# Rebalance of the MLP depthwise-convolution taps between TensorE and VectorE, with the VectorE interleave points derived from the tap order

A Trainium2 kernel in raw Bass, reviewed for correctness before it was run.

## The reference

~~~python
import numpy as np
import jax
import jax.numpy as jnp
def _softmax(x, axis=-1):
    return jax.nn.softmax(x, axis=axis)
def _gelu(x):
    return jax.nn.gelu(x, approximate=True)
def _silu(x):
    return jax.nn.silu(x)
def _sigmoid(x):
    return jax.nn.sigmoid(x)
def _layernorm(x, axis=-1, eps=1e-05):
    m = jnp.mean(x, axis=axis, keepdims=True)
    v = jnp.var(x, axis=axis, keepdims=True)
    return (x - m) / jnp.sqrt(v + eps)
def _scatter_add(tgt, idx, src, axis=0):
    return tgt.at[idx].add(src)
def _segment_sum(src, seg, n):
    return jax.ops.segment_sum(src, seg, n)
kernel_name = 'mk_conv_seq_d2_conv_nchw128_r4_f4dc82'
def setup_inputs(seed: int=0):
    np.random.seed(seed)
    _w = jnp.asarray
    def _rec_inputs():
        import jax
        import jax.numpy as jnp
        _gk = jax.random.key(seed)
        x = -0.0003929 + 0.9999 * jax.random.normal(jax.random.fold_in(_gk, 1), (32, 32, 16, 16), jnp.float32)
        return x
    x = _rec_inputs()
    def _L0_conv_setup():
        import jax, jax.numpy as jnp
        import numpy as np
        from jax import lax
        DIM = 32
        HEADS = 4
        MLP_RATIO = 4
        EPS = 1e-05
        def _conv(x, w, b, groups=1, pad=0):
            y = lax.conv_general_dilated(x, w, window_strides=(1, 1), padding=[(pad, pad), (pad, pad)], feature_group_count=groups, dimension_numbers=('NCHW', 'OIHW', 'NCHW'))
            return y + b[None, :, None, None]
        def _avg_pool_3s2p1(x):
            s = lax.reduce_window(x, 0.0, lax.add, (1, 1, 3, 3), (1, 1, 2, 2), [(0, 0), (0, 0), (1, 1), (1, 1)])
            return s / 9.0
        def _max_pool_2s2(x):
            return lax.reduce_window(x, -jnp.inf, lax.max, (1, 1, 2, 2), (1, 1, 2, 2), [(0, 0), (0, 0), (0, 0), (0, 0)])
        def _biasfree_ln(x, w):
            mu = jnp.mean(x, axis=1, keepdims=True)
            var = jnp.mean((x - mu) ** 2, axis=1, keepdims=True)
            return x / jnp.sqrt(var + EPS) * w[None, :, None, None]
        def _gelu(x):
            return jax.nn.gelu(x, approximate=False)
        def _elgca_attn(x, dw_w, dw_b, qkvl_w, qkvl_b):
            B, C, H, W = x.shape
            C2, C4 = (C // 2, C // 4)
            x1, x2 = (x[:, :C2], x[:, C2:])
            x1 = _gelu(_conv(x1, dw_w, dw_b, groups=C2, pad=1))
            x2 = _gelu(_conv(x2, qkvl_w, qkvl_b))
            x2 = x2.reshape(B, HEADS, C4, H, W)
            q = jnp.sum(x2[:, :HEADS - 3], axis=1)
            k = x2[:, HEADS - 3]
            v = x2[:, HEADS - 2].reshape(B, C4, H * W)
            lfeat = x2[:, HEADS - 1]
            qf = _avg_pool_3s2p1(q).reshape(B, C4, -1)
            kf = _max_pool_2s2(k).reshape(B, C4, -1)
            qk = jnp.einsum('bcn,bdn->bcd', qf, kf)
            attn = jnp.swapaxes(jax.nn.softmax(qk, axis=1), 1, 2)
            out = jnp.einsum('bcd,bdn->bcn', attn, v).reshape(B, C4, H, W)
            return jnp.concatenate([x1, lfeat, out], axis=1)
        def _elgca_mlp(x, fc1_w, fc1_b, pos_w, pos_b, fc2_w, fc2_b):
            h = _gelu(_conv(x, fc1_w, fc1_b))
            h = h + _gelu(_conv(h, pos_w, pos_b, groups=h.shape[1], pad=1))
            return _conv(h, fc2_w, fc2_b)
        key = jax.random.key(seed)
        ks = jax.random.split(key, 10)
        C = DIM
        C2, C4, CH = (C // 2, C // 4, C * MLP_RATIO)
        s = 0.05
        return {'x': jax.random.normal(ks[0], (32, C, 16, 16), dtype=jnp.float32), 'ln1_w': jnp.ones((C,), jnp.float32), 'ln2_w': jnp.ones((C,), jnp.float32), 'dw_w': jax.random.normal(ks[1], (C2, 1, 3, 3), jnp.float32) * s, 'dw_b': jnp.zeros((C2,), jnp.float32), 'qkvl_w': jax.random.normal(ks[2], (C4 * HEADS, C2, 1, 1), jnp.float32) * s, 'qkvl_b': jnp.zeros((C4 * HEADS,), jnp.float32), 'fc1_w': jax.random.normal(ks[3], (CH, C, 1, 1), jnp.float32) * s, 'fc1_b': jnp.zeros((CH,), jnp.float32), 'pos_w': jax.random.normal(ks[4], (CH, 1, 3, 3), jnp.float32) * s, 'pos_b': jnp.zeros((CH,), jnp.float32), 'fc2_w': jax.random.normal(ks[5], (C, CH, 1, 1), jnp.float32) * s, 'fc2_b': jnp.zeros((C,), jnp.float32)}
    _L0_conv_all = _L0_conv_setup()
    _L0_conv_in = {k: v for k, v in _L0_conv_all.items() if k in ('ln1_w', 'ln2_w', 'dw_w', 'dw_b', 'qkvl_w', 'qkvl_b', 'fc1_w', 'fc1_b', 'pos_w', 'pos_b', 'fc2_w', 'fc2_b')}
    del _L0_conv_all
    def _L1_conv_setup():
        import jax, jax.numpy as jnp
        import numpy as np
        B, C, H, W = (4, 32, 16, 16)
        key = jax.random.key(seed)
        ks = jax.random.split(key, 4)
        X = jax.random.normal(ks[0], (B, C, H, W), dtype=jnp.float32)
        Wq = jax.random.normal(ks[1], (C, C), dtype=jnp.float32) * 0.05
        Wk = jax.random.normal(ks[2], (C, C), dtype=jnp.float32) * 0.05
        Wv = jax.random.normal(ks[3], (C, C), dtype=jnp.float32) * 0.05
        bq = jnp.zeros((C,), dtype=jnp.float32)
        bk = jnp.zeros((C,), dtype=jnp.float32)
        bv = jnp.zeros((C,), dtype=jnp.float32)
        return {'X': X, 'Wq': Wq, 'bq': bq, 'Wk': Wk, 'bk': bk, 'Wv': Wv, 'bv': bv}
    _L1_conv_all = _L1_conv_setup()
    _L1_conv_in = {k: v for k, v in _L1_conv_all.items() if k in ('Wq', 'bq', 'Wk', 'bk', 'Wv', 'bv')}
    del _L1_conv_all
    return {'x': x, 'L0_conv_ln1_w': _L0_conv_in['ln1_w'], 'L0_conv_ln2_w': _L0_conv_in['ln2_w'], 'L0_conv_dw_w': _L0_conv_in['dw_w'], 'L0_conv_dw_b': _L0_conv_in['dw_b'], 'L0_conv_qkvl_w': _L0_conv_in['qkvl_w'], 'L0_conv_qkvl_b': _L0_conv_in['qkvl_b'], 'L0_conv_fc1_w': _L0_conv_in['fc1_w'], 'L0_conv_fc1_b': _L0_conv_in['fc1_b'], 'L0_conv_pos_w': _L0_conv_in['pos_w'], 'L0_conv_pos_b': _L0_conv_in['pos_b'], 'L0_conv_fc2_w': _L0_conv_in['fc2_w'], 'L0_conv_fc2_b': _L0_conv_in['fc2_b'], 'L1_conv_Wq': _L1_conv_in['Wq'], 'L1_conv_bq': _L1_conv_in['bq'], 'L1_conv_Wk': _L1_conv_in['Wk'], 'L1_conv_bk': _L1_conv_in['bk'], 'L1_conv_Wv': _L1_conv_in['Wv'], 'L1_conv_bv': _L1_conv_in['bv']}
def reference(x, L0_conv_ln1_w, L0_conv_ln2_w, L0_conv_dw_w, L0_conv_dw_b, L0_conv_qkvl_w, L0_conv_qkvl_b, L0_conv_fc1_w, L0_conv_fc1_b, L0_conv_pos_w, L0_conv_pos_b, L0_conv_fc2_w, L0_conv_fc2_b, L1_conv_Wq, L1_conv_bq, L1_conv_Wk, L1_conv_bk, L1_conv_Wv, L1_conv_bv):
    import jax
    import jax.numpy as jnp
    def _L0_conv_ref(x, ln1_w, ln2_w, dw_w, dw_b, qkvl_w, qkvl_b, fc1_w, fc1_b, pos_w, pos_b, fc2_w, fc2_b):
        import jax, jax.numpy as jnp
        import numpy as np
        from jax import lax
        DIM = 32
        HEADS = 4
        MLP_RATIO = 4
        EPS = 1e-05
        def _conv(x, w, b, groups=1, pad=0):
            y = lax.conv_general_dilated(x, w, window_strides=(1, 1), padding=[(pad, pad), (pad, pad)], feature_group_count=groups, dimension_numbers=('NCHW', 'OIHW', 'NCHW'))
            return y + b[None, :, None, None]
        def _avg_pool_3s2p1(x):
            s = lax.reduce_window(x, 0.0, lax.add, (1, 1, 3, 3), (1, 1, 2, 2), [(0, 0), (0, 0), (1, 1), (1, 1)])
            return s / 9.0
        def _max_pool_2s2(x):
            return lax.reduce_window(x, -jnp.inf, lax.max, (1, 1, 2, 2), (1, 1, 2, 2), [(0, 0), (0, 0), (0, 0), (0, 0)])
        def _biasfree_ln(x, w):
            mu = jnp.mean(x, axis=1, keepdims=True)
            var = jnp.mean((x - mu) ** 2, axis=1, keepdims=True)
            return x / jnp.sqrt(var + EPS) * w[None, :, None, None]
        def _gelu(x):
            return jax.nn.gelu(x, approximate=False)
        def _elgca_attn(x, dw_w, dw_b, qkvl_w, qkvl_b):
            B, C, H, W = x.shape
            C2, C4 = (C // 2, C // 4)
            x1, x2 = (x[:, :C2], x[:, C2:])
            x1 = _gelu(_conv(x1, dw_w, dw_b, groups=C2, pad=1))
            x2 = _gelu(_conv(x2, qkvl_w, qkvl_b))
            x2 = x2.reshape(B, HEADS, C4, H, W)
            q = jnp.sum(x2[:, :HEADS - 3], axis=1)
            k = x2[:, HEADS - 3]
            v = x2[:, HEADS - 2].reshape(B, C4, H * W)
            lfeat = x2[:, HEADS - 1]
            qf = _avg_pool_3s2p1(q).reshape(B, C4, -1)
            kf = _max_pool_2s2(k).reshape(B, C4, -1)
            qk = jnp.einsum('bcn,bdn->bcd', qf, kf)
            attn = jnp.swapaxes(jax.nn.softmax(qk, axis=1), 1, 2)
            out = jnp.einsum('bcd,bdn->bcn', attn, v).reshape(B, C4, H, W)
            return jnp.concatenate([x1, lfeat, out], axis=1)
        def _elgca_mlp(x, fc1_w, fc1_b, pos_w, pos_b, fc2_w, fc2_b):
            h = _gelu(_conv(x, fc1_w, fc1_b))
            h = h + _gelu(_conv(h, pos_w, pos_b, groups=h.shape[1], pad=1))
            return _conv(h, fc2_w, fc2_b)
        h = _biasfree_ln(x, ln1_w)
        h = _elgca_attn(h, dw_w, dw_b, qkvl_w, qkvl_b)
        out = h + x
        m = _biasfree_ln(out, ln2_w)
        m = _elgca_mlp(m, fc1_w, fc1_b, pos_w, pos_b, fc2_w, fc2_b)
        return out + m
    def _L1_conv_ref(X, Wq, bq, Wk, bk, Wv, bv):
        import jax, jax.numpy as jnp
        import numpy as np
        B, C, H, W = (4, 32, 16, 16)
        b, c, h, w = X.shape
        hw = h * w
        def proj(Wm, bias):
            y = jnp.einsum('bchw,oc->bohw', X, Wm) + bias[None, :, None, None]
            return y.reshape(b, c, hw).transpose(0, 2, 1)
        q = proj(Wq, bq)
        k = proj(Wk, bk)
        v = proj(Wv, bv)
        scores = jnp.einsum('bic,bjc->bij', q, k)
        a = jax.nn.softmax(scores, axis=1)
        x = jnp.einsum('bij,bjc->bic', a, v)
        x = x.transpose(0, 2, 1).reshape(b, c, h, w)
        return X + x
    def _gn(v, G=32, eps=1e-05):
        B_, C_, H_, W_ = v.shape
        g = v.reshape(B_, G, C_ // G, H_, W_)
        m = jnp.mean(g, axis=(2, 3, 4), keepdims=True)
        s = jnp.var(g, axis=(2, 3, 4), keepdims=True)
        return ((g - m) / jnp.sqrt(s + eps)).reshape(v.shape)
    def _ln_c(v, eps=1e-06):
        m = jnp.mean(v, axis=1, keepdims=True)
        s = jnp.var(v, axis=1, keepdims=True)
        return (v - m) / jnp.sqrt(s + eps)
    def _ln_t(v, eps=1e-05):
        m = jnp.mean(v, axis=-1, keepdims=True)
        s = jnp.var(v, axis=-1, keepdims=True)
        return (v - m) / jnp.sqrt(s + eps)
    def _to_tokens(v):
        B_, C_, H_, W_ = v.shape
        return v.reshape(B_, C_, H_ * W_).transpose(0, 2, 1)
    def _from_tokens(t, like):
        B_, C_, H_, W_ = like.shape
        return t.transpose(0, 2, 1).reshape(B_, C_, H_, W_)
    x = _L0_conv_ref(x, L0_conv_ln1_w, L0_conv_ln2_w, L0_conv_dw_w, L0_conv_dw_b, L0_conv_qkvl_w, L0_conv_qkvl_b, L0_conv_fc1_w, L0_conv_fc1_b, L0_conv_pos_w, L0_conv_pos_b, L0_conv_fc2_w, L0_conv_fc2_b)
    x = _L1_conv_ref(x, L1_conv_Wq, L1_conv_bq, L1_conv_Wk, L1_conv_bk, L1_conv_Wv, L1_conv_bv)
    return x
_drawn_inputs = setup_inputs
def setup_inputs(seed=0):
    import zlib
    import numpy as np
    out = dict(_drawn_inputs(seed))
    spreads = {'L0_conv_ln1_w': (1.0, 0.6),
     'L0_conv_ln2_w': (1.0, 0.6),
     'L0_conv_dw_b': (0.0, 0.1),
     'L0_conv_qkvl_b': (0.0, 0.407),
     'L0_conv_fc1_b': (0.0, 0.1),
     'L0_conv_pos_b': (0.0, 0.1),
     'L0_conv_fc2_b': (0.0, 0.1),
     'L1_conv_bq': (0.0, 0.8),
     'L1_conv_bk': (0.0, 0.427),
     'L1_conv_bv': (0.0, 0.1)}
    factors = {'L0_conv_pos_w': 8.0}
    for name, (base, spread) in spreads.items():
        noise = np.random.default_rng([zlib.crc32(name.encode()), seed]).standard_normal(out[name].shape)
        drawn = base * np.exp(spread * noise) if base else spread * noise
        out[name] = jnp.asarray(drawn.astype(out[name].dtype))
    for name, factor in factors.items():
        out[name] = (out[name] * factor).astype(out[name].dtype)
    return out
~~~

## The kernel before

This version passed the check below.

~~~python
from contextlib import ExitStack
import concourse.bass as bass
from concourse import mybir
ALU = mybir.AluOpType
ACT = mybir.ActivationFunctionType
F32 = mybir.dt.float32
AX_X = mybir.AxisListType.X
P = 128
C = 32
G = P // C
B = 32
SIDE = 16
NPIX = SIDE * SIDE
HALVES = 2
BH = B // G // HALVES
COLS = BH * NPIX
BANK = 512
NB = COLS // BANK
C2, C4 = C // 2, C // 4
HID = 128
ROW = SIDE + 1
PROWS = (SIDE + 2) * BH + 1
PADDED = PROWS * ROW
INNER = BH * ROW + 1
ROWS = SIDE * BH
PAIRS = BH // 2
CLASSES = 4
POOLED = NPIX // 4
UNITS = BH * G
TILES = HALVES * G
BATCH_ORDER = [0, 2, 1, 3]
LN_EPS = 1e-5
TAPS = [(dy, dx) for dy in (-1, 0, 1) for dx in (-1, 0, 1)]
CENTRE = 4
ATTN_TAP_ORDER = [4, 0, 1, 2, 3, 5, 6, 7, 8]
ATTN_PE_TAPS = 4
ATTN_DVE_TAPS = len(ATTN_TAP_ORDER) - ATTN_PE_TAPS
ATTN_STEPS = NB * ATTN_PE_TAPS
MLP_PE_TAPS = [3, 3, 3, 3, 3, 3, 3, 4]
def mlp_tap_order():
    order, tail = [], []
    for i in range(TILES):
        own = [(i, tap) for tap in range(MLP_PE_TAPS[i], 9)]
        lead = own[:len(own) // 2]
        for j in range(max(len(tail), len(lead))):
            order += tail[j:j + 1] + lead[j:j + 1]
        tail = own[len(own) // 2:]
    return order + tail
TAP_ORDER = mlp_tap_order()
DVE_AT = {"m1": 4, "X0": 31, "keys0": 33, "values0": 35}
TAPS_AFTER_UNIT = [0, 0, 1, 1, 1, 1, 1, 1, 1, 1, 1, 1, 0, 0, 0, 0]
CONV7_AT = (3, 6)
EXP_PARTS = [range(0, 3), range(3, 9), range(9, UNITS)]
AV_LAG = 9
TAPS_DONE = {at: n + 1 for n, at in enumerate(TAP_ORDER)}
def columns(sizes):
    at, out = 0, {}
    for name, n in sizes:
        out[name] = (at, at + n)
        at += n
    return out, at
FIRST_COLS, FIRST_N = columns([("centre", P), ("ident", P), ("mean", P), ("ln1_w", 1), ("ln2_w", 1)])
SECOND_COLS, SECOND_N = columns([
    ("attn_w", 9), ("attn_b", 1), ("qk_w", 2 * G * C4),
    ("qk_brow", 2 * G * C4), ("ones", P), ("pool", CLASSES * P), ("keep", P), ("is_v", 1),
    ("attn_taps", ATTN_PE_TAPS * P),
])
THIRD_COLS, THIRD_N = columns([
    ("fc1_w", G * HID), ("fc1_b", 1), ("mlp_taps", P * 9), ("pos_w", 9), ("pos_b", 1),
    ("fc2_w", C), ("fc2_b", 1), ("wq", P), ("wk", P), ("wv", P), ("bq", 1), ("bk", 1), ("bv", P),
    ("minus_own", G),
])
def build(nc, x_in, first_in, second_in, third_in, out):
    with ExitStack() as ctx:
        def sb(name, shape):
            return ctx.enter_context(nc.sbuf_tensor(name, shape, F32))
        def sem(name):
            return ctx.enter_context(nc.semaphore(name))
        def half_sems(name):
            return [sem(f"{name}{H}") for H in range(HALVES)]
        ps = ctx.enter_context(nc.psum_tensor("ps", [P, 8, BANK], F32))
        x = sb("x", [P, HALVES, COLS])
        first = sb("first", [P, FIRST_N])
        second = sb("second", [P, SECOND_N])
        third = sb("third", [P, THIRD_N])
        padded = sb("padded", [P, HALVES * (1 + G), PADDED])
        acc = sb("acc", [P, TILES, COLS])
        eps_col = sb("eps_col", [P, 1])
        qk_tok = sb("qk_tok", [P, HALVES, PAIRS * CLASSES * 2 * G * C4])
        kf = sb("kf", [P, HALVES, PAIRS, P])
        qf = sb("qf", [P, HALVES, PAIRS, G * C4])
        att = sb("att", [P, HALVES, BH, C4])
        att_max = sb("att_max", [P, HALVES, BH])
        att_sum = sb("att_sum", [P, HALVES, BH])
        att_inv = sb("att_inv", [P, HALVES, BH])
        att_blocks = sb("att_blocks", [P, HALVES, BH, P])
        mix_w = sb("mix_w", [P, HALVES, BH, P])
        res1 = sb("res1", [P, HALVES, COLS])
        skip = sb("skip", [P, HALVES, COLS])
        m = sb("m", [P, HALVES, COLS])
        X = sb("X", [P, HALVES, COLS])
        v_tok = sb("v_tok", [P, HALVES * BH, 2, G, C])
        prob = sb("prob", [P, 2, G, 2, NPIX])
        k_bias = sb("k_bias", [P, G])
        smin = sb("smin", [P, HALVES * UNITS, 2])
        psum_row = sb("psum_row", [P, HALVES * BH, 2, G])
        inv_row = sb("inv_row", [P, HALVES * BH, 2, G])
        y_out = sb("y_out", [P, HALVES * BH, NPIX])
        def attn_acc(H):
            return acc[:, G * H, :]
        def squares(H):
            return acc[:, G * H + 1, :]
        def rstd(H):
            return acc[:, G * H + 2, :]
        def norm_parity(H):
            return acc[:, G * H + 3, :].rearrange("p (k n) -> p k n", k=CLASSES)
        def k_split(H):
            lo = HALVES + G * H
            return padded[:, lo:lo + G, :].rearrange("p n c -> p (n c)")[:, 0:G * COLS].rearrange(
                "p (g c) -> p g c", g=G)
        def c1(name):
            return first[:, FIRST_COLS[name][0]:FIRST_COLS[name][1]]
        def c2(name):
            return second[:, SECOND_COLS[name][0]:SECOND_COLS[name][1]]
        def c3(name):
            return third[:, THIRD_COLS[name][0]:THIRD_COLS[name][1]]
        def big(H):
            return ps[:, 4 * H:4 * H + NB, :]
        def conv_banks(H):
            return ps[:, 4 * H + NB:4 * H + 2 * NB, :]
        def small(H, which):
            return ps[:, 4 * H + NB + which, :]
        def flat(banks):
            return banks.rearrange("p n c -> p (n c)")
        def tap_view(buf, tap, bank=None):
            dy, dx = TAPS[tap]
            off = INNER + dy * BH * ROW + dx
            n = ROWS if bank is None else ROWS // NB
            off += 0 if bank is None else bank * n * ROW
            return padded[:, buf, off:off + n * ROW].rearrange("p (r s) -> p r s", s=ROW)[:, :, 0:SIDE]
        def rows(ap):
            return ap.rearrange("p (r s) -> p r s", s=SIDE)
        def by_batch(ap):
            return ap.rearrange("p (y b s) -> p b y s", b=BH, s=SIDE)
        def score_bank(H, u):
            return u % 3 if H == 0 else (4, 5, 6, 0, 1, 2)[u % 6]
        SCORES_AHEAD = (3, 6)
        def av_bank(H, b):
            return 3 if H == 0 else (7, 3)[b % 2]
        x_loaded = half_sems("x_loaded")
        first_loaded, second_loaded, third_loaded = sem("first_loaded"), sem("second_loaded"), sem("third_loaded")
        eps_set, attn_border_zeroed, kf_zeroed, blocks_zeroed, mlp_border_zeroed = (
            sem("eps_set"), sem("attn_border_zeroed"), sem("kf_zeroed"), sem("blocks_zeroed"),
            sem("mlp_border_zeroed"))
        centred, squared, var_ready, log_ready, rstd_ready, normed = (
            half_sems("centred"), half_sems("squared"), half_sems("var_ready"), half_sems("log_ready"),
            half_sems("rstd_ready"), half_sems("normed"))
        parity_split, qk_proj, qk_gelu, k_pooled, q_pooled, q_scaled = (
            half_sems("parity_split"), half_sems("qk_proj"), half_sems("qk_gelu"), half_sems("k_pooled"),
            half_sems("q_pooled"), half_sems("q_scaled"))
        att_scores, att_exp_in, att_exp, att_placed, att_turned, mix_ready = (
            half_sems("att_scores"), half_sems("att_exp_in"), half_sems("att_exp"), half_sems("att_placed"),
            half_sems("att_turned"), half_sems("mix_ready"))
        attn_conv_pe, attn_gelu, mixed, res1_ready = (
            half_sems("attn_conv_pe"), half_sems("attn_gelu"), half_sems("mixed"), half_sems("res1_ready"))
        attn_sum, skip_ready = half_sems("attn_sum"), half_sems("skip_ready")
        fc1_done, hid_gelu, conv_pe, conv_sum, conv_gelu = (
            sem("fc1_done"), sem("hid_gelu"), sem("conv_pe"), sem("conv_sum"), sem("conv_gelu"))
        fc2_done, X_ready = half_sems("fc2_done"), half_sems("X_ready")
        q_proj, q_ready, k_proj, k_low_ready, k_ready, v_proj, v_ready = (
            half_sems("q_proj"), half_sems("q_ready"), half_sems("k_proj"), half_sems("k_low_ready"),
            half_sems("k_ready"), half_sems("v_proj"), half_sems("v_ready"))
        k_bias_ready = sem("k_bias_ready")
        scores_done, min_ready, exp_done, v_scaled, av_done, y_ready, stored = (
            sem("scores_done"), sem("min_ready"), sem("exp_done"), sem("v_scaled"), sem("av_done"),
            sem("y_ready"), sem("stored"))
        dve_chain = sem("dve_chain")
        block = ctx.enter_context(nc.Block())
        @block.sync
        def _(sp):
            for H in range(HALVES):
                sp.dma_start(x[:, H, :], x_in[:, H * COLS:(H + 1) * COLS]).then_inc(x_loaded[H], 16)
            sp.dma_start(second[:, :], second_in).then_inc(second_loaded, 16)
            sp.dma_start(third[:, :], third_in).then_inc(third_loaded, 16)
            for beta in range(HALVES * BH):
                sp.wait_ge(y_ready, beta + 1)
                sp.dma_start(out[:, beta * NPIX:(beta + 1) * NPIX], y_out[:, beta, :]).then_inc(stored, 16)
            sp.wait_ge(stored, 16 * HALVES * BH)
        @block.gpsimd
        def _(pool):
            def zero_border(lo, hi, zeroed):
                tiles = padded[:, lo:hi, :]
                last_rows = (PROWS - 1 - BH) * ROW
                pool.memset(tiles[:, :, 0:BH * ROW], 0.0).then_inc(zeroed, 1)
                pool.memset(tiles[:, :, last_rows:PADDED], 0.0).then_inc(zeroed, 1)
                pool.memset(tiles[:, :, BH * ROW:last_rows].rearrange("p n (r s) -> p n r s", s=ROW)[:, :, :, 0:1],
                            0.0).then_inc(zeroed, 1)
            pool.memset(eps_col[:, :], LN_EPS).then_inc(eps_set, 1)
            zero_border(0, HALVES, attn_border_zeroed)
            pool.memset(kf[:, :, :, :], 0.0).then_inc(kf_zeroed, 1)
            pool.memset(att_blocks[:, :, :, :], 0.0).then_inc(blocks_zeroed, 1)
            zero_border(HALVES, HALVES + TILES, mlp_border_zeroed)
            pool.wait_ge(third_loaded, 16)
            for H in range(HALVES):
                pool.wait_ge(res1_ready[H], 1)
                pool.tensor_scalar(skip[:, H, :].rearrange("p (b y s) -> p b y s", b=BH, s=SIDE),
                                   by_batch(res1[:, H, :]), c3("fc2_b"), None, ALU.add).then_inc(skip_ready[H], 1)
        @block.tensor
        def _(pe):
            def centre(ln, H, src):
                for n in range(NB):
                    last = pe.matmul(big(H)[:, n, :], c1("centre"), src[:, H, n * BANK:(n + 1) * BANK],
                                     start=True, stop=True)
                last.then_inc(centred[H], 1)
            def variance(ln, H):
                pe.wait_ge(squared[H], ln + 1)
                for n in range(NB):
                    last = pe.matmul(big(H)[:, n, :], c1("mean"), squares(H)[:, n * BANK:(n + 1) * BANK],
                                     start=True, stop=True)
                last.then_inc(var_ready[H], 1)
            def qk(H):
                pe.wait_ge(parity_split[H], 1)
                pe.matmul(small(H, 0), c2("ones")[0:1, :],
                          c2("qk_brow")[0:1, :].unsqueeze(1).to_broadcast([1, PAIRS * CLASSES, 2 * G * C4]),
                          start=True, stop=False)
                for pair in range(PAIRS):
                    for cl in range(CLASSES):
                        at = (pair * CLASSES + cl) * 2 * G * C4
                        last = pe.matmul(small(H, 0)[:, at:at + 2 * G * C4],
                                         norm_parity(H)[:, cl, pair * P:(pair + 1) * P],
                                         c2("qk_w"), start=False, stop=(pair, cl) == (PAIRS - 1, CLASSES - 1))
                last.then_inc(qk_proj[H], 1)
            def attn_conv(H, first_step, last_step):
                pe.wait_ge(normed[H], 1)
                for step in range(first_step, last_step):
                    n, i = step // ATTN_PE_TAPS, step % ATTN_PE_TAPS
                    last = pe.matmul(big(H)[:, n, :], c2("attn_taps")[:, i * P:(i + 1) * P],
                                     tap_view(H, ATTN_TAP_ORDER[i], n), start=i == 0, stop=i == ATTN_PE_TAPS - 1)
                if last_step == ATTN_STEPS:
                    last.then_inc(attn_conv_pe[H], 1)
            def pool_queries(H):
                pe.wait_ge(qk_gelu[H], 1)
                q_cols = qk_tok[:, H, :].rearrange("p (a k w d) -> p a k w d", a=PAIRS, k=CLASSES, w=2)
                for cl in range(CLASSES):
                    last = pe.matmul(small(H, 1)[:, 64:64 + PAIRS * G * C4], c2("pool")[:, cl * P:(cl + 1) * P],
                                     q_cols[:, :, cl, 0, :], start=cl == 0, stop=cl == CLASSES - 1)
                last.then_inc(q_pooled[H], 1)
            def channel_scores(H):
                pe.wait_ge(k_pooled[H], 1)
                pe.wait_ge(q_scaled[H], 1)
                for b in BATCH_ORDER:
                    pair, half = b // 2, b % 2
                    lo = POOLED * half
                    last = pe.matmul(small(H, half)[:, 128 + pair * G * C4:128 + (pair + 1) * G * C4],
                                     kf[lo:lo + POOLED, H, pair, :], qf[lo:lo + POOLED, H, pair, :],
                                     start=True, stop=True)
                last.then_inc(att_scores[H], 1)
            def turn(H):
                pe.wait_ge(att_placed[H], 1)
                for b in range(BH):
                    last = pe.transpose(small(H, 0)[:, b * P:(b + 1) * P], att_blocks[:, H, b, :], c1("ident"))
                last.then_inc(att_turned[H], 1)
            def mix(H):
                pe.wait_ge(mix_ready[H], 1)
                pe.wait_ge(attn_gelu[H], 1)
                for s, b in enumerate(BATCH_ORDER):
                    at = b * NPIX
                    last = pe.matmul(big(H)[:, at // BANK, at % BANK:at % BANK + NPIX], mix_w[:, H, s, :],
                                     by_batch(attn_acc(H))[:, b, :, :], start=True, stop=True)
                last.then_inc(mixed[H], 1)
            def centre2(H):
                pe.wait_ge(res1_ready[H], 1)
                centre(1, H, res1)
            def fc1(i):
                H, g = i // G, i % G
                if g == 0:
                    pe.wait_ge(normed[H], 2)
                else:
                    pe.wait_ge(hid_gelu, i)
                w = c3("fc1_w")[:, g * HID:(g + 1) * HID]
                for n in range(NB):
                    last = pe.matmul(big(H)[:, n, :], w, m[:, H, n * BANK:(n + 1) * BANK], start=True, stop=True)
                last.then_inc(fc1_done, 1)
            def conv(i, banks=range(NB)):
                H, g = i // G, i % G
                pe.wait_ge(hid_gelu, i + 1)
                if g >= 1:
                    pe.wait_ge(conv_sum, TAPS_DONE[i - 1, MLP_PE_TAPS[i - 1]])
                for n in banks:
                    for tap in range(MLP_PE_TAPS[i]):
                        last = pe.matmul(conv_banks(H)[:, n, :], c3("mlp_taps")[:, tap * P:(tap + 1) * P],
                                         tap_view(HALVES + i, tap, n), start=tap == 0,
                                         stop=tap == MLP_PE_TAPS[i] - 1)
                if banks[-1] == NB - 1:
                    last.then_inc(conv_pe, 1)
            def fc2(H):
                pe.wait_ge(conv_gelu, G * (H + 1))
                for n in range(NB):
                    for part in range(2):
                        for g in range(G):
                            i = G * H + g
                            h = padded[:, HALVES + i, INNER:INNER + ROWS * ROW].rearrange(
                                "p (y b s) -> p b y s", b=BH, s=ROW)[:, :, :, 0:SIDE]
                            rhs = (h, by_batch(acc[:, i, :]))[part][:, 2 * n:2 * n + 2, :, :]
                            last = pe.matmul(big(H)[C * g:C * (g + 1), n, :], c3("fc2_w"), rhs,
                                             start=part == 0, stop=part == 1)
                last.then_inc(fc2_done[H], 1)
            def channel_proj(name, done, H, banks):
                for n in range(NB):
                    last = pe.matmul(banks[:, n, :], c3(name), X[:, H, n * BANK:(n + 1) * BANK],
                                     start=True, stop=True)
                last.then_inc(done[H], 1)
            def queries_and_keys(H):
                pe.wait_ge(X_ready[H], 1)
                channel_proj("wq", q_proj, H, big(H))
                channel_proj("wk", k_proj, H, conv_banks(H))
            def values(H):
                if H == 0:
                    pe.wait_ge(q_ready[0], 1)
                else:
                    pe.wait_ge(exp_done, UNITS)
                for b in range(BH):
                    for jt in range(2):
                        at = (2 * b + jt) * P
                        last = pe.matmul(ps[:, at // BANK, at % BANK:at % BANK + P],
                                         X[:, H, at:at + P], c3("wv"),
                                         start=True, stop=True)
                last.then_inc(v_proj[H], 1)
            def scores(H, u):
                b, g = u // G, u % G
                ahead = SCORES_AHEAD[H]
                if u == 0:
                    pe.wait_ge(q_ready[H], 1)
                    pe.wait_ge(k_ready[H], 1)
                    if H == 0:
                        pe.wait_ge(v_ready[0], 1)
                if H == 1 and u == 3:
                    pe.wait_ge(v_ready[1], 1)
                if u >= ahead:
                    pe.wait_ge(exp_done, UNITS * H + u - ahead + 1)
                for jt in range(2):
                    at = b * NPIX + jt * P
                    last = pe.matmul(ps[:, score_bank(H, u), jt * NPIX:(jt + 1) * NPIX],
                                     k_split(H)[:, g, at:at + P], m[:, H, b * NPIX:(b + 1) * NPIX],
                                     start=True, stop=True)
                last.then_inc(scores_done, 1)
            def weighted_values(H, b):
                beta = BH * H + b
                pe.wait_ge(v_scaled, beta + 1)
                if beta > 0 and (H, b) != (1, 0):
                    pe.wait_ge(y_ready, beta if H == 0 else max(BH, beta - 1))
                for jt in range(2):
                    for g in range(G):
                        last = pe.matmul(ps[C * g:C * (g + 1), av_bank(H, b), 0:NPIX], v_tok[:, beta, jt, g, :],
                                         prob[:, beta % 2, g, jt, :], start=jt == 0, stop=jt == 1)
                last.then_inc(av_done, 1)
            pe.wait_ge(first_loaded, 16)
            for H in range(HALVES):
                pe.wait_ge(x_loaded[H], 16)
                centre(0, H, x)
                variance(0, H)
            pe.wait_ge(second_loaded, 16)
            pe.wait_ge(attn_border_zeroed, 3)
            attn_conv(0, 0, 2)
            qk(0)
            attn_conv(0, 2, 4)
            pool_queries(0)
            attn_conv(0, 4, 5)
            pe.wait_ge(kf_zeroed, 1)
            channel_scores(0)
            attn_conv(0, 5, ATTN_STEPS)
            qk(1)
            pe.wait_ge(blocks_zeroed, 1)
            turn(0)
            attn_conv(1, 0, 2)
            pool_queries(1)
            attn_conv(1, 2, 3)
            mix(0)
            attn_conv(1, 3, 6)
            channel_scores(1)
            centre2(0)
            attn_conv(1, 6, ATTN_STEPS)
            variance(1, 0)
            turn(1)
            pe.wait_ge(third_loaded, 16)
            pe.wait_ge(mlp_border_zeroed, 3)
            mix(1)
            fc1(0)
            centre2(1)
            conv(0)
            variance(1, 1)
            fc1(1)
            fc1(2)
            conv(1)
            fc1(3)
            conv(2)
            fc1(4)
            conv(3)
            fc1(5)
            conv(4)
            fc1(6)
            conv(5)
            fc2(0)
            queries_and_keys(0)
            conv(6, range(0, 1))
            values(0)
            conv(6, range(1, NB))
            fc1(7)
            for u in range(UNITS):
                scores(0, u)
                if u == CONV7_AT[0]:
                    conv(7, range(0, 1))
                if u == CONV7_AT[1]:
                    conv(7, range(1, NB))
                if u >= 6 and u % G == 2:
                    weighted_values(0, (u - 6) // G)
            weighted_values(0, BH - 1)
            fc2(1)
            queries_and_keys(1)
            values(1)
            for u in range(UNITS):
                scores(1, u)
                if u >= AV_LAG and (u - AV_LAG) % G == 0:
                    weighted_values(1, (u - AV_LAG) // G)
            for b in range((UNITS - 1 - AV_LAG) // G + 1, BH):
                weighted_values(1, b)
        @block.scalar
        def _(act):
            def square(ln, H):
                act.wait_ge(centred[H], ln + 1)
                act.activation(squares(H), flat(big(H)), ACT.Square).then_inc(squared[H], 1)
            def inverse_root(ln, H):
                act.wait_ge(var_ready[H], ln + 1)
                act.activation(rstd(H), flat(big(H)), ACT.Ln, bias=eps_col[:, :]).then_inc(log_ready[H], 1)
                act.wait_ge(log_ready[H], ln + 1)
                act.activation(rstd(H), rstd(H), ACT.Exp, scale=-0.5).then_inc(rstd_ready[H], 1)
            def split_parities(H):
                act.wait_ge(normed[H], 1)
                whole = padded[:, H, INNER:INNER + ROWS * ROW].rearrange("p (y b s) -> p b y s", b=BH, s=ROW)
                for cl in range(CLASSES):
                    last = act.activation(
                        norm_parity(H)[:, cl, :].rearrange("p (b i j) -> p b i j", b=BH, j=SIDE // 2),
                        whole[:, :, cl // 2::2, cl % 2:SIDE:2], ACT.Copy)
                last.then_inc(parity_split[H], 1)
            def qk_act(H):
                act.wait_ge(qk_proj[H], 1)
                act.activation(qk_tok[:, H, :], small(H, 0), ACT.Gelu).then_inc(qk_gelu[H], 1)
            def scale_queries(H):
                act.wait_ge(q_pooled[H], 1)
                act.activation(qf[:, H, :, :].rearrange("p a d -> p (a d)"),
                               small(H, 1)[:, 64:64 + PAIRS * G * C4], ACT.Copy, scale=1.0 / 9.0
                               ).then_inc(q_scaled[H], 1)
            def channel_exp(H):
                act.wait_ge(att_exp_in[H], 1)
                act.activation(att[:, H, :, :], att[:, H, :, :], ACT.Exp).then_inc(att_exp[H], 1)
            def attn_act(H):
                act.wait_ge(second_loaded, 16)
                act.wait_ge(attn_sum[H], ATTN_DVE_TAPS + 1)
                act.activation(attn_acc(H), attn_acc(H), ACT.Gelu, bias=c2("attn_b")).then_inc(attn_gelu[H], 1)
            def hidden(i):
                act.wait_ge(fc1_done, i + 1)
                act.activation(tap_view(HALVES + i, CENTRE), rows(flat(big(i // G))),
                               ACT.Gelu, bias=c3("fc1_b")).then_inc(hid_gelu, 1)
            def conv_act(i):
                act.wait_ge(conv_sum, TAPS_DONE[i, 8])
                act.activation(acc[:, i, :], acc[:, i, :], ACT.Gelu, bias=c3("pos_b")).then_inc(conv_gelu, 1)
            def queries(H):
                act.wait_ge(q_proj[H], 1)
                act.activation(m[:, H, :], flat(big(H)), ACT.Identity, bias=c3("bq")).then_inc(q_ready[H], 1)
            def high_keys(H):
                act.wait_ge(k_bias_ready, 1)
                act.wait_ge(k_low_ready[H], 1)
                for g in range(2, G):
                    last = act.activation(k_split(H)[:, g, :], flat(conv_banks(H)),
                                          ACT.Identity, scale=c3("minus_own")[:, g:g + 1], bias=k_bias[:, g:g + 1])
                last.then_inc(k_ready[H], 1)
            def pixel_exp(H, units):
                for u in units:
                    b, g = u // G, u % G
                    beta, unit = BH * H + b, UNITS * H + u
                    act.wait_ge(min_ready, unit + 1)
                    if g == 0 and beta >= 2:
                        act.wait_ge(av_done, beta - 1)
                    for jt in range(2):
                        last = act.activation(prob[:, beta % 2, g, jt, :],
                                              ps[:, score_bank(H, u), jt * NPIX:(jt + 1) * NPIX],
                                              ACT.Exp, scale=-1.0, bias=smin[:, unit, jt:jt + 1],
                                              accum_out=psum_row[:, beta, jt, g:g + 1])
                    last.then_inc(exp_done, 1)
            act.dma_start(first[:, :], first_in).then_inc(first_loaded, 16)
            act.preload_act_table_set("natural_log_exp_and_others")
            act.wait_ge(eps_set, 1)
            square(0, 0)
            inverse_root(0, 0)
            square(0, 1)
            split_parities(0)
            inverse_root(0, 1)
            split_parities(1)
            act.preload_act_table_set("gelu_and_others")
            qk_act(0)
            scale_queries(0)
            act.preload_act_table_set("natural_log_exp_and_others")
            channel_exp(0)
            act.preload_act_table_set("gelu_and_others")
            qk_act(1)
            attn_act(0)
            scale_queries(1)
            act.preload_act_table_set("natural_log_exp_and_others")
            channel_exp(1)
            square(1, 0)
            inverse_root(1, 0)
            act.preload_act_table_set("gelu_and_others")
            attn_act(1)
            act.wait_ge(third_loaded, 16)
            hidden(0)
            square(1, 1)
            act.preload_act_table_set("natural_log_exp_and_others")
            inverse_root(1, 1)
            act.preload_act_table_set("gelu_and_others")
            hidden(1)
            hidden(2)
            conv_act(0)
            hidden(3)
            hidden(4)
            conv_act(1)
            hidden(5)
            conv_act(2)
            hidden(6)
            conv_act(3)
            queries(0)
            high_keys(0)
            hidden(7)
            for i, units in enumerate(EXP_PARTS):
                conv_act(G + i)
                act.preload_act_table_set("natural_log_exp_and_others")
                pixel_exp(0, units)
                act.preload_act_table_set("gelu_and_others")
            conv_act(TILES - 1)
            act.preload_act_table_set("natural_log_exp_and_others")
            queries(1)
            high_keys(1)
            pixel_exp(1, range(UNITS))
        @block.vector
        def _(dve):
            count = [0]
            def link(ins):
                count[0] += 1
                ins.then_inc(dve_chain, 1)
                dve.wait_ge(dve_chain, count[0])
            def attn_taps(H, js):
                for j in js:
                    tap = ATTN_TAP_ORDER[ATTN_PE_TAPS + j]
                    w = c2("attn_w")[:, tap:tap + 1]
                    if j == 0:
                        dve.wait_ge(normed[H], 1)
                        dve.tensor_scalar(rows(attn_acc(H)), tap_view(H, tap), w, None, ALU.mult
                                          ).then_inc(attn_sum[H], 1)
                    else:
                        dve.wait_ge(attn_sum[H], j)
                        dve.scalar_tensor_tensor(out=rows(attn_acc(H)), in0=tap_view(H, tap), scalar=w,
                                                 in1=rows(attn_acc(H)), op0=ALU.mult, op1=ALU.add
                                                 ).then_inc(attn_sum[H], 1)
            def add_pe_taps(H):
                dve.wait_ge(attn_conv_pe[H], 1)
                dve.wait_ge(attn_sum[H], ATTN_DVE_TAPS)
                dve.tensor_tensor(attn_acc(H), attn_acc(H), flat(big(H)), ALU.add).then_inc(attn_sum[H], 1)
            def pool_keys(H):
                dve.wait_ge(qk_gelu[H], 1)
                k_cols = qk_tok[:, H, :].rearrange("p (a k w g d) -> p a w g d k", a=PAIRS, k=CLASSES, w=2, g=G)
                for pair in range(PAIRS):
                    ins = dve.tensor_reduce(
                        kf[:, H, pair, :].rearrange("p (g s) -> p g s", g=G)[:, :, C - C4:C],
                        k_cols[:, pair, 1, :, :, :], AX_X, ALU.max)
                ins.then_inc(k_pooled[H], 1)
            def softmax_in(H):
                dve.wait_ge(att_scores[H], 1)
                blocks = conv_banks(H)[:, :, 128:128 + PAIRS * G * C4].rearrange(
                    "p h (a g d) -> p h a g d", a=PAIRS, g=G)
                for g in range(G):
                    ins = dve.tensor_copy(
                        att[C * g:C * (g + 1), H, :, :].rearrange("p (h a) d -> p h a d", h=2),
                        blocks[C * g:C * (g + 1), :, :, g, :])
                link(ins)
                link(dve.tensor_reduce(att_max[:, H, :], att[:, H, :, :], AX_X, ALU.max))
                dve.tensor_tensor(att[:, H, :, :], att[:, H, :, :],
                                  att_max[:, H, :].unsqueeze(2).to_broadcast([P, BH, C4]), ALU.subtract
                                  ).then_inc(att_exp_in[H], 1)
            def softmax_out(H):
                dve.wait_ge(att_exp[H], 1)
                link(dve.tensor_reduce(att_sum[:, H, :], att[:, H, :, :], AX_X, ALU.add))
                link(dve.reciprocal(att_inv[:, H, :], att_sum[:, H, :]))
                link(dve.tensor_scalar(att_inv[:, H, :], att_inv[:, H, :], c2("is_v"), None, ALU.mult))
                for g in range(G):
                    sl = slice(C * g, C * (g + 1))
                    ins = dve.tensor_tensor(att_blocks[sl, H, :, C * (g + 1) - C4:C * (g + 1)], att[sl, H, :, :],
                                            att_inv[sl, H, :].unsqueeze(2).to_broadcast([C, BH, C4]), ALU.mult)
                ins.then_inc(att_placed[H], 1)
            def mix_weights(H):
                dve.wait_ge(att_turned[H], 1)
                dve.tensor_tensor(mix_w[:, H, :, :], small(H, 0).rearrange("p (b c) -> p b c", b=BH),
                                  c2("keep").unsqueeze(1).to_broadcast([P, BH, P]), ALU.add
                                  ).then_inc(mix_ready[H], 1)
            def residual(H):
                dve.wait_ge(mixed[H], 1)
                dve.tensor_tensor(by_batch(res1[:, H, :]),
                                  big(H).rearrange("p n (b y s) -> p (n b) y s", y=SIDE, s=SIDE),
                                  by_batch(x[:, H, :]), ALU.add).then_inc(res1_ready[H], 1)
            def normalise(H):
                dve.wait_ge(rstd_ready[H], 2)
                dve.wait_ge(res1_ready[H], 1)
                dve.scalar_tensor_tensor(out=m[:, H, :], in0=res1[:, H, :], scalar=c1("ln2_w"),
                                         in1=rstd(H), op0=ALU.mult, op1=ALU.mult).then_inc(normed[H], 1)
            def conv_taps(first_step, last_step):
                for i, tap in TAP_ORDER[first_step:last_step]:
                    if tap == MLP_PE_TAPS[i]:
                        dve.wait_ge(conv_pe, i + 1)
                        so_far = flat(conv_banks(i // G))
                    else:
                        dve.wait_ge(conv_sum, TAPS_DONE[i, tap - 1])
                        so_far = acc[:, i, :]
                    dve.scalar_tensor_tensor(out=rows(acc[:, i, :]), in0=tap_view(HALVES + i, tap),
                                             scalar=c3("pos_w")[:, tap:tap + 1], in1=rows(so_far),
                                             op0=ALU.mult, op1=ALU.add).then_inc(conv_sum, 1)
            def finish_block(H):
                dve.wait_ge(fc2_done[H], 1)
                dve.wait_ge(skip_ready[H], 1)
                dve.tensor_tensor(X[:, H, :], flat(big(H)), skip[:, H, :], ALU.add).then_inc(X_ready[H], 1)
            def keys(H):
                dve.wait_ge(k_proj[H], 1)
                for g in range(2):
                    ins = dve.tensor_scalar(k_split(H)[:, g, :], flat(conv_banks(H)),
                                            c3("bk"), c3("minus_own")[:, g:g + 1], ALU.add, ALU.mult)
                ins.then_inc(k_low_ready[H], 1)
            def values(H):
                dve.wait_ge(v_proj[H], 1)
                dve.tensor_tensor(v_tok[:, H * BH:(H + 1) * BH, :, :, :].rearrange("p b j g c -> p (b j) (g c)"),
                                  ps[:, 0:NB, :].rearrange("p n (t c) -> p (n t) c", c=P),
                                  c3("bv").unsqueeze(1).to_broadcast([P, 2 * BH, P]), ALU.add
                                  ).then_inc(v_ready[H], 1)
            def minima(H, u):
                unit = UNITS * H + u
                dve.wait_ge(scores_done, unit + 1)
                dve.tensor_reduce(smin[:, unit, :],
                                  ps[:, score_bank(H, u), :].rearrange("p (t i) -> p t i", t=2),
                                  AX_X, ALU.min).then_inc(min_ready, 1)
            def scale_values(H, b):
                beta = BH * H + b
                dve.wait_ge(exp_done, G * (beta + 1))
                dve.wait_ge(v_ready[H], 1)
                link(dve.reciprocal(inv_row[:, beta, :, :], psum_row[:, beta, :, :]))
                v = v_tok[:, beta, :, :, :].rearrange("p j g c -> p (j g) c")
                dve.tensor_tensor(v, v, inv_row[:, beta, :, :].rearrange("p j g -> p (j g)").unsqueeze(2)
                                  .to_broadcast([P, 2 * G, C]), ALU.mult).then_inc(v_scaled, 1)
            def finish(H, b):
                beta = BH * H + b
                dve.wait_ge(av_done, beta + 1)
                dve.tensor_tensor(y_out[:, beta, :], ps[:, av_bank(H, b), 0:NPIX],
                                  X[:, H, b * NPIX:(b + 1) * NPIX], ALU.add).then_inc(y_ready, 1)
            def normalise_input(H):
                dve.wait_ge(x_loaded[H], 16)
                dve.wait_ge(first_loaded, 16)
                dve.wait_ge(rstd_ready[H], 1)
                dve.scalar_tensor_tensor(out=tap_view(H, CENTRE), in0=rows(x[:, H, :]), scalar=c1("ln1_w"),
                                         in1=rows(rstd(H)), op0=ALU.mult, op1=ALU.mult
                                         ).then_inc(normed[H], 1)
            normalise_input(0)
            dve.wait_ge(second_loaded, 16)
            dve.wait_ge(attn_border_zeroed, 3)
            attn_taps(0, range(0, 2))
            normalise_input(1)
            attn_taps(0, range(2, ATTN_DVE_TAPS))
            dve.wait_ge(kf_zeroed, 1)
            pool_keys(0)
            attn_taps(1, range(0, 1))
            softmax_in(0)
            attn_taps(1, range(1, 2))
            dve.wait_ge(blocks_zeroed, 1)
            softmax_out(0)
            attn_taps(1, range(2, 3))
            mix_weights(0)
            add_pe_taps(0)
            pool_keys(1)
            attn_taps(1, range(3, ATTN_DVE_TAPS))
            residual(0)
            softmax_in(1)
            softmax_out(1)
            add_pe_taps(1)
            mix_weights(1)
            normalise(0)
            residual(1)
            dve.wait_ge(third_loaded, 16)
            dve.wait_ge(mlp_border_zeroed, 3)
            dve.tensor_scalar(k_bias[:, :], c3("minus_own"), c3("bk"), None, ALU.mult).then_inc(k_bias_ready, 1)
            conv_taps(0, DVE_AT["m1"])
            normalise(1)
            conv_taps(DVE_AT["m1"], DVE_AT["X0"])
            finish_block(0)
            conv_taps(DVE_AT["X0"], DVE_AT["keys0"])
            keys(0)
            conv_taps(DVE_AT["keys0"], DVE_AT["values0"])
            values(0)
            at = DVE_AT["values0"]
            for u in range(UNITS):
                minima(0, u)
                if u >= 5 and u % G == 1:
                    scale_values(0, u // G - 1)
                if u >= 8 and u % G == 0:
                    finish(0, u // G - 2)
                conv_taps(at, at + TAPS_AFTER_UNIT[u])
                at += TAPS_AFTER_UNIT[u]
            conv_taps(at, at + 2)
            at += 2
            scale_values(0, BH - 1)
            finish(0, BH - 2)
            conv_taps(at, len(TAP_ORDER))
            finish(0, BH - 1)
            finish_block(1)
            keys(1)
            values(1)
            for u in range(UNITS):
                minima(1, u)
                if u >= 6 and u % G == 2:
                    scale_values(1, (u - 6) // G)
                if u >= 11 and u % G == 3:
                    finish(1, (u - 11) // G)
            scale_values(1, BH - 1)
            finish(1, BH - 2)
            finish(1, BH - 1)
def kernel(x, L0_conv_ln1_w, L0_conv_ln2_w, L0_conv_dw_w, L0_conv_dw_b, L0_conv_qkvl_w, L0_conv_qkvl_b,
           L0_conv_fc1_w, L0_conv_fc1_b, L0_conv_pos_w, L0_conv_pos_b, L0_conv_fc2_w, L0_conv_fc2_b,
           L1_conv_Wq, L1_conv_bq, L1_conv_Wk, L1_conv_bk, L1_conv_Wv, L1_conv_bv):
    import numpy as np
    import concourse.bacc as bacc
    from concourse.bass_utils import run_bass_kernel_spmd
    f = np.float32
    def arr(a):
        return np.asarray(a)
    def tiled(a):
        return np.tile(arr(a).reshape(-1, 1), (G, 1))
    def blocks(w):
        w = arr(w)
        out = np.zeros((P, P), f)
        for g in range(G):
            out[C * g:C * (g + 1), C * g:C * (g + 1)] = w
        return out
    def diagonal(v):
        out = np.zeros((len(v), len(v)), f)
        out[np.arange(len(v)), np.arange(len(v))] = v
        return out
    slot = np.arange(P) % C
    centre = blocks(np.eye(C, dtype=f) - f(1) / f(C))
    ident = np.eye(P, dtype=f)
    mean = blocks(np.full((C, C), f(1) / f(C)))
    side2 = SIDE // 2
    pool = np.zeros((P, CLASSES, P), f)
    for cl in range(CLASSES):
        for half in range(2):
            for i in range(side2):
                for j in range(side2):
                    for a in ((i,) if cl // 2 == 0 else (i - 1, i)):
                        for b in ((j,) if cl % 2 == 0 else (j - 1, j)):
                            if a >= 0 and b >= 0:
                                pool[half * POOLED + a * side2 + b, cl, half * POOLED + i * side2 + j] = 1
    keep = diagonal((slot < C - C4).astype(f))
    is_v = (slot >= C - C4).astype(f).reshape(P, 1)
    minus_own = np.where(np.arange(P)[:, None] // C == np.arange(G)[None, :], f(-1), f(0)).astype(f)
    ones = np.zeros((P, P), f)
    ones[0] = 1
    dw = arr(L0_conv_dw_w).reshape(C2, 9)
    wall = arr(L0_conv_qkvl_w).reshape(4, C4, C2)
    ball = arr(L0_conv_qkvl_b).reshape(4, C4)
    taps = []
    for tap in ATTN_TAP_ORDER[:ATTN_PE_TAPS]:
        w = np.zeros((C, C), f)
        w[:C2, :C2] = diagonal(dw[:, tap])
        if tap == CENTRE:
            w[C2:, C2:C2 + C4] = wall[3].T
            w[C2:, C2 + C4:] = wall[2].T
        taps.append(blocks(w))
    attn_w = np.zeros((C, 9), f)
    attn_w[:C2] = dw
    attn_b = np.concatenate([arr(L0_conv_dw_b), ball[3], ball[2]])
    qk_w = np.zeros((P, 2, G, C4), f)
    qk_brow = np.zeros((P, 2, G, C4), f)
    for g in range(G):
        for which in range(2):
            qk_w[C * g + C2:C * (g + 1), which, g] = wall[which].T
            qk_brow[0, which, g] = ball[which]
    fc1 = arr(L0_conv_fc1_w).reshape(HID, C).T
    fc1_w = np.zeros((P, G, HID), f)
    for g in range(G):
        fc1_w[C * g:C * (g + 1), g] = fc1
    pos = arr(L0_conv_pos_w).reshape(HID, 9)
    def side_by_side(cols, n, **parts):
        out = np.zeros((P, n), f)
        for name, (a, b) in cols.items():
            out[:, a:b] = parts[name].reshape(P, b - a)
        return out
    first = side_by_side(FIRST_COLS, FIRST_N, centre=centre, ident=ident, mean=mean,
                         ln1_w=tiled(L0_conv_ln1_w), ln2_w=tiled(L0_conv_ln2_w))
    second = side_by_side(SECOND_COLS, SECOND_N, attn_taps=np.concatenate(taps, 1), attn_w=np.tile(attn_w, (G, 1)),
                          attn_b=tiled(attn_b), qk_w=qk_w, qk_brow=qk_brow, ones=ones, pool=pool, keep=keep,
                          is_v=is_v)
    third = side_by_side(THIRD_COLS, THIRD_N, fc1_w=fc1_w, fc1_b=arr(L0_conv_fc1_b),
                         mlp_taps=np.concatenate([diagonal(pos[:, t]) for t in range(9)], 1), pos_w=pos,
                         pos_b=arr(L0_conv_pos_b), fc2_w=arr(L0_conv_fc2_w).reshape(C, HID).T,
                         fc2_b=tiled(L0_conv_fc2_b), wq=blocks(arr(L1_conv_Wq).T), wk=blocks(arr(L1_conv_Wk).T),
                         wv=blocks(arr(L1_conv_Wv).T), bq=tiled(L1_conv_bq), bk=tiled(L1_conv_bk),
                         bv=np.broadcast_to(np.tile(arr(L1_conv_bv), G), (P, P)),
                         minus_own=minus_own)
    xs = arr(x).reshape(G, HALVES, BH, C, SIDE, SIDE).transpose(0, 3, 1, 4, 2, 5).reshape(P, HALVES * COLS)
    nc = bacc.Bacc("TRN2", target_bir_lowering=False, num_devices=1)
    arrays = {"x_in": np.ascontiguousarray(xs), "first_in": first, "second_in": second, "third_in": third}
    args = [nc.dram_tensor(n, a.shape, F32, kind="ExternalInput").ap() for n, a in arrays.items()]
    args.append(nc.dram_tensor("y", (P, HALVES * COLS), F32, kind="ExternalOutput").ap())
    build(nc, *args)
    r = run_bass_kernel_spmd(nc, [arrays], core_ids=[0])
    y = np.asarray(r.results[0]["y"]).reshape(G, C, HALVES, BH, SIDE, SIDE)
    return y.transpose(0, 2, 3, 1, 4, 5).reshape(B, C, SIDE, SIDE)
~~~

## The change

The depthwise 3x3 convolution of the MLP is shared between TensorE, which runs the first taps as diagonal matmuls, and VectorE, which adds the rest. For the four tiles of the first half, one more tap moves from TensorE to VectorE. The positions at which VectorE interleaves `normalise(1)`, `finish_block(0)`, `keys(0)` and `values(0)` are now computed from `TAPS_DONE`, so that they follow the new tap order.

~~~diff
--- before.py
+++ after.py
@@ -35,9 +35,9 @@
 ATTN_TAP_ORDER = [4, 0, 1, 2, 3, 5, 6, 7, 8]
 ATTN_PE_TAPS = 4
 ATTN_DVE_TAPS = len(ATTN_TAP_ORDER) - ATTN_PE_TAPS
 ATTN_STEPS = NB * ATTN_PE_TAPS
-MLP_PE_TAPS = [3, 3, 3, 3, 3, 3, 3, 4]
+MLP_PE_TAPS = [2, 2, 2, 2, 3, 3, 3, 4]
 def mlp_tap_order():
     order, tail = [], []
     for i in range(TILES):
         own = [(i, tap) for tap in range(MLP_PE_TAPS[i], 9)]
@@ -46,14 +46,15 @@
             order += tail[j:j + 1] + lead[j:j + 1]
         tail = own[len(own) // 2:]
     return order + tail
 TAP_ORDER = mlp_tap_order()
-DVE_AT = {"m1": 4, "X0": 31, "keys0": 33, "values0": 35}
+TAPS_DONE = {at: n + 1 for n, at in enumerate(TAP_ORDER)}
+DVE_AT = {"m1": TAPS_DONE[0, 8], "X0": TAPS_DONE[3, 8] + 4, "keys0": TAPS_DONE[3, 8] + 6,
+          "values0": TAPS_DONE[3, 8] + 8}
 TAPS_AFTER_UNIT = [0, 0, 1, 1, 1, 1, 1, 1, 1, 1, 1, 1, 0, 0, 0, 0]
 CONV7_AT = (3, 6)
 EXP_PARTS = [range(0, 3), range(3, 9), range(9, UNITS)]
 AV_LAG = 9
-TAPS_DONE = {at: n + 1 for n, at in enumerate(TAP_ORDER)}
 def columns(sizes):
     at, out = 0, {}
     for name, n in sizes:
         out[name] = (at, at + n)
~~~

## The check

The check is the build for the chip, then a run in the instruction-level simulator with its race detector on. The run must end, and the outputs must be finite and agree with the reference within bounds. The ways it can end:

A. it passes
B. a data race: two accesses to the same memory (SBUF, PSUM or DRAM) that nothing orders, a PSUM bank conflict among them
C. a semaphore race: a wait that different increments can meet, or an increment or clear that is not ordered with a wait and can change what the wait sees
D. deadlock or hang: instructions wait on each other for ever, whether the build finds the cycle, the simulator stops, or the run times out
E. NaN or inf turns up in an output or on the way
F. wrong values: finite, but they differ from the reference by more than the check allows
G. a read of memory that was never written or still holds another tile's data, or an access out of bounds
H. the build refuses the kernel: no space, an operand or instruction that the hardware rules do not allow, or a check of the builder such as low-precision accumulation
I. the chip stops the program with an error

## The review, before the run

**Tap order, worked out.** Tiles 0–3 now own taps 2..8, with lead 2,3,4 and tail 5,6,7,8. The order is (0,2) (0,3) (0,4) at 1–3, then (0,5) (1,2) (0,6) (1,3) (0,7) (1,4) (0,8) at 4–10.
- `TAPS_DONE[1,2]`=5, `[1,8]`=17, `[2,2]`=12, `[2,8]`=24, `[3,2]`=19, `[3,8]`=31.
- `[4,3]`=26, `[5,3]`=33, `[6,3]`=39, `[7,4]`=45, `[7,8]`=51.
- The unequal tail and lead (4 against 3) are handled by the slices `tail[j:j + 1] + lead[j:j + 1]`. Each tile's taps stay ascending, so `conv_sum >= TAPS_DONE[i, tap - 1]` always refers to an earlier VectorE instruction.

**Coverage.** `DVE_AT` becomes m1=10, X0=35, keys0=37, values0=39. The unit loop adds sum(`TAPS_AFTER_UNIT`)=10, reaching 49, and `conv_taps(at, at + 2)` reaches 51, the total. No tap is skipped or repeated. From (5,4) onward the sequence is the old one shifted by four: X0 still follows (5,4), keys0 (5,5), values0 (6,3).

**Least trusted place: `normalise(1)` moves from after tap 4 to after tap 10.** VectorE must now pass (1,2), which waits `conv_pe >= 2`, before it raises `normed[1]` to 2.
- `conv(1)` needs `hid_gelu >= 2` and `conv_sum >= 1`. On TensorE it follows `fc1(2)`, which also needs `hid_gelu >= 2`.
- `hidden(1)` follows `inverse_root(1, 1)` on ScalarE. That needs `variance(1, 1)`, `square(1, 1)` and `centre2(1)`, which need only `res1_ready[1]`, raised before any tap.
- The first wait on `normed[1] >= 2` is `fc1(4)`, behind `conv(2)`, which needs `conv_sum >= 5`. Nothing before `conv(1)` needs `normalise(1)`, so there is no cycle.

**The rest of the pipeline.**
- ScalarE: `conv_act(0)` waits for 10 with `hidden(3)` and `hidden(4)` behind it. Taps 5–10 need only `conv_pe` 2, already reachable.
- `conv(3)` waits for 12, and tap 12 needs `conv(2)`. `conv(5)` waits for 26, and tap 26 needs `conv(4)`. `conv_act(3)` waits for 31.
- Tap 33 needs `conv(5)`, issued before `fc2(0)`. Tap 39 needs both parts of `conv(6)`. On TensorE those surround `values(0)`, which waits only for `q_ready[0]`, so VectorE's own `values(0)` is not needed first.
- `conv(7)` needs 39, passed before the score loop. Tap 45 comes after unit 7 and `conv(7)` ends after score 6.

**PSUM conv banks.** `conv(i)` overwrites them after `TAPS_DONE[i - 1, MLP_PE_TAPS[i - 1]]`. The reader test `tap == MLP_PE_TAPS[i]` uses the same list, so both sides moved together. With two matmuls, `start=tap == 0` and `stop` at tap 1 still bracket each bank.

**Aliases in `acc`.** `rstd(1)` is `acc[:, 6]`, read by `normalise(1)` after tap 10 and first overwritten at tap 39. That tap waits on `conv(6)`, which lies behind `fc1(4)` and so behind `normed[1]`. `squares(0)` in `acc[:, 1]` is overwritten at tap 5, after `conv_pe` 2, with `variance(1, 0)` earlier on TensorE. `rstd(0)` in `acc[:, 2]` goes at tap 12 and `norm_parity(0)` in `acc[:, 3]` at tap 19, both behind their readers.

**`k_split(0)` over padded tiles 2–5.** `keys(0)` waits `k_proj`, which follows `X_ready`, `fc2(0)`, `conv_gelu >= 4` and `conv_sum >= 31`. All taps of tiles 0–3 are done by then.

**Bounds and numerics.** Tap 2 is new to the MLP part of VectorE. Its offset is 69-68+1=2 and its end 1090, inside `PADDED`=1241; borders are zeroed before VectorE passes `mlp_border_zeroed`. It is the same fp32 sum with one term moved. Each instruction has at most one PSUM input and starts at partition 0.

**Semaphores.** `conv_sum` still has one producer, in order, and reaches 51. `TAPS_DONE` is defined before `DVE_AT` uses it.

Chances: A 95, B 1.5, C 0.5, D 1.5, E 0.2, F 0.7, G 0.3, H 0.2, I 0.1.
Forecast: A

## The result

The version passed the check.

## An earlier try

An earlier version of this change deadlocked:

~~~text
DeadlockException: Deadlock detected!
simulate(): machine quiescent with 26 timeline(s) still parked — deadlock:
  core 0 I-1100: parked on SemWait { wait: SyncWait { sync_type: semaphore, id: 96, ant_name: Some("barrier_Pool_Activation_PE_DVE_SP_gather"), wait_mode: sem_ge_imm, wait_value: Some(4), wait_reg: None }, receive_overhead_ns: 8 }
  core 0 I-346: parked on DeviceAcquire { device: Engine { engine: PE, component: WAIT_STAGE }, role: OTHER, parts: DeviceParts { mask: 65535, mode: 0 } }
  core 0 I-346: parked on SemWait { wait: SyncWait { sync_type: semaphore, id: 184, ant_name: Some("exp_done"), wait_mode: sem_ge_imm, wait_value: Some(4), wait_reg: None }, receive_overhead_ns: 29 }
  core 0 I-347: parked on DeviceAcquire { device: Engine { engine: PE, component: WAIT_STAGE }, role: OTHER, parts: DeviceParts { mask: 65535, mode: 0 } }
  core 0 I-349: parked on DeviceAcquire { device: Engine { engine: PE, component: WAIT_STAGE }, role: OTHER, parts: DeviceParts { mask: 65535, mode: 0 } }
  core 0 I-57: parked on SemWait { wait: SyncWait { sync_type: semaphore, id: 187, ant_name: Some("y_ready"), wait_mode: sem_ge_imm, wait_value: Some(1), wait_reg: None }, receive_overhead_ns: 0 }
[cut]
~~~

From that version to this one:

~~~diff
--- before.py
+++ after.py
@@ -36,7 +36,7 @@
 ATTN_PE_TAPS = 4
 ATTN_DVE_TAPS = len(ATTN_TAP_ORDER) - ATTN_PE_TAPS
 ATTN_STEPS = NB * ATTN_PE_TAPS
-MLP_PE_TAPS = [3, 3, 3, 3, 3, 3, 3, 4]
+MLP_PE_TAPS = [2, 2, 2, 2, 3, 3, 3, 4]
 def mlp_tap_order():
     order, tail = [], []
     for i in range(TILES):
~~~

## Which parts matter

Each of these was run through the same check:

- the change without its part at lines 39 to 39 (from `MLP_PE_TAPS = [3, 3, 3, 3, 3, 3, 3, 4]`) of the kernel before: deadlocked ("DeadlockException: Deadlock detected! / simulate(): machine quiescent with 26 timeline(s) still parked — deadlock: /   core 0 I-1100: parked on SemWait { wait: SyncWait { sync_type: semaphore, id: 96, ant_name: Some("barrier_Pool_Activation_PE_DVE_SP_gather"), wait_mode: sem_ge_imm, wait_value: Some(4), wait_reg: None }, receive_overhead_ns: 8 }")
- the change without its part at lines 55 to 55 (from `TAPS_DONE = {at: n + 1 for n, at in enumerate(TAP_ORDER)}`) of the kernel before: passed the check

## Why

The change has two linked parts, the tap counts and the positions derived from them. A deadlocked run and the count below show that both must agree with a loop the diff does not touch.

**Riskiest place: the first-half unit loop.** Three schedules meet here.
- VectorE starts at `at = DVE_AT["values0"]` and adds `TAPS_AFTER_UNIT`, one tap per unit from unit 2 to unit 11. At unit 5 it calls `scale_values(0, u // G - 1)`, which waits `dve.wait_ge(exp_done, G * (beta + 1))`, that is 4.
- ScalarE runs `conv_act(4)`, `pixel_exp` for units 0–2, `conv_act(5)`, then units 3–8. The fourth `exp_done` lies behind `conv_act(5)`, which waits `act.wait_ge(conv_sum, TAPS_DONE[i, 8])`.
- So tap (5,8) must be finished before VectorE reaches unit 5's `scale_values`.

In this version `TAPS_DONE[3, 8]` is 31, so values0 is 39. Units 2, 3 and 4 bring the count to 40, 41 and 42, and `TAPS_DONE[5, 8]` is 42. The margin is zero taps.

**The earlier try.** With `MLP_PE_TAPS = [3, 3, 3, 3, 3, 3, 3, 4]`, (3,8) is tap 26 and (5,8) is tap 38, so values0 is 34.
- VectorE issues taps 35, 36 and 37 after units 2–4. It then stops in `scale_values(0, 0)` for `exp_done` 4, with tap 38 next in its code.
- ScalarE stops in `conv_act(5)` for `conv_sum` 38, with unit 3's exponential behind it.

Each engine holds what the other needs. TensorE only follows. The printed wait on `exp_done` of 4 can only be `scores(0, 6)`, since 6 − 3 + 1 = 4 and no other TensorE wait on `exp_done` has that value. The VectorE and ScalarE lines are cut from the message, so the cycle itself comes from counting the code.

The old constant 35 put tap 38 after unit 4, just in time. The expression `TAPS_DONE[3, 8] + 8` is one lower for three TensorE taps, because there tail and lead have equal length. With a four-tap tail, (3,8) falls after (4,5), and the expression lands after (6,3), as the old constant did.

Keeping the old constants with the new tap counts would also hang by count, and sooner: VectorE would have issued 35 + 2 = 37 taps when it waits in `minima(0, 4)` for `scores(0, 4)`, which on TensorE stands behind `conv(7)` and its wait for `conv_sum` 39. That is not run.

**Later in the same loop.** `conv_act(6)` waits for tap 48, reached after unit 10. Before it, VectorE needs at most `exp_done` 8 (`scale_values(0, 1)`, and `scores(0, 10)` behind `minima(0, 10)`). Units 0–8 supply 9.

**`normalise(1)` after tap 10.** Taps 5–10 need `conv_pe` 2. `conv(1)` depends on `hidden(1)`, and that chain needs `res1_ready[1]`, not `normalise(1)`. The first TensorE wait on `normed[1]` at 2 is `fc1(4)`, later in code. In the earlier try this call stood after tap 8 and TensorE still got as far as `scores(0, 6)`.

**PSUM reuse.** `conv` and `conv_taps` both use `MLP_PE_TAPS`, so the first reader of each bank and the wait that guards it move together.

**The definition of `TAPS_DONE`.** The run without the deletion of the later line passed. Removing the second definition is tidying.

No run isolates the move of m1, and none tries other offsets with the new tap counts.

## On a chip

No chip run is shown. The Trainium skill, "VectorE: DVE Perf Modes", warns that on trn2 dense completion increments from one engine can deadlock another, and this kernel raises semaphores closely from several engines. Whether that matters here is open.

## The review in hindsight

The forecast was right. The step that decided it is "From (5,4) onward the sequence is the old one shifted by four: X0 still follows (5,4), keys0 (5,5), values0 (6,3)." That is correct, and it carries the old pairing of taps with units into the new version. Tap (5,8) therefore still follows unit 4.

There is one real flaw. The review used that shift under "Coverage" and, apart from placing tap 45 after unit 7, counted the loop only as "sum(`TAPS_AFTER_UNIT`)=10, reaching 49". It never set `scale_values(0, 0)`, which waits for `exp_done` 4, against `conv_act(5)`, which waits for `conv_sum` 42. There the margin is zero taps, and there the earlier try hung.

It named the move of `normalise(1)` as the least trusted place, and the count shows more room there. Comparing values0 plus 3 with `TAPS_DONE[5, 8]` would have pointed to the tight spot, and would have shown that the offset 8 fits these tap counts but not the former ones.

## What to carry to other kernels

When interleave points are derived from an order table, recount every hand-written loop that consumes them. A derived start that is one step early can deadlock a loop the diff does not touch. For each pair of engines, write down which step must finish before the other's next wait and compute the margin in steps. A matching total number of steps does not show this: the code of the earlier try covered every tap once and the run still hung.
